# A change to a kernel

A Trainium2 kernel in raw Bass. Each change is traced through the code before it is run; then its result is given, and at the end why.

## The inputs

From the reference program:

~~~python
kernel_name = 'mk_gnn_ffn_d2_gnn_r8_99e1e2'
~~~

The reference program's inputs, by name, type and shape:

~~~text
x: float32 [1250, 512]
src: int32 [20000]
dst: int32 [20000]
L0_gnn_W: float32 [512, 1536]
L0_ffn_gate_w: float32 [512, 8]
L0_ffn_w1: float32 [8, 512, 256]
L0_ffn_w2: float32 [8, 256, 256]
L0_ffn_w3: float32 [8, 256, 512]
L0_ffn_n1: float32 [8, 256]
L0_ffn_n2: float32 [8, 256]
L1_gnn_W: float32 [512, 512]
L1_gnn_b: float32 [512]
L1_gnn_gamma: float32 [512]
L1_gnn_beta: float32 [512]
L1_ffn_w_gating: float32 [512, 6]
L1_ffn_gamma: float32 [512]
L1_ffn_w1: float32 [6, 512, 256]
L1_ffn_w2: float32 [6, 256, 512]
~~~

## The kernel

This version passes the check below. Parts that the changes do not touch are left out, as marked.

~~~python
import math
from contextlib import ExitStack
import concourse.bass as bass
from concourse import mybir
F32 = mybir.dt.float32
BF16 = mybir.dt.bfloat16
I32 = mybir.dt.int32
U32 = mybir.dt.uint32
U16 = mybir.dt.uint16
ALU = mybir.AluOpType
ACT = mybir.ActivationFunctionType
X_AXIS = mybir.AxisListType.X
N, E = 1250, 20000
P, T = 125, 10
D, C = 512, 4
HEADS, DH = 8, 64
# ... lines 17 to 29 left out
TM = 128
E0, H0, K0 = 8, 256, 2
MT0 = (K0 * N + E0 * (TM - 1)) // TM
E1, H1 = 6, 256
MT1 = (N + E1 * (TM - 1)) // TM
LANES = 3
LN_EPS, RMS_EPS, GATE_EPS = 1e-5, 1e-6, 1e-9
# ... lines 37 to 40 left out
KPIECES = ((0, 417), (417, 834), (834, N))
PAIRS = HEADS // 2
# ... lines 43 to 50 stand in the diff
def gnn_moe_kernel(nc, x, src, dst, L0_gnn_W, L0_ffn_gate_w, L0_ffn_w1, L0_ffn_w2, L0_ffn_w3,
                   L0_ffn_n1, L0_ffn_n2, L1_gnn_W, L1_gnn_b, L1_gnn_gamma, L1_gnn_beta,
# ... lines 53 to 61 stand in the diff
            return ctx.enter_context(nc.sbuf_tensor(name, shape, dt))
        def sem(name):
            return ctx.enter_context(nc.semaphore(name))
        X = sb("X", [P, T, D])
        XN = sb("XN", [P, T, D])
        XT = sb("XT", [128, C, N])
        R_W = sb("R_W", [128, 6144])
        R_B = sb("R_B", [128, 22500])
        R_A = sb("R_A", [128, 7680])
# ... lines 71 to 93 left out
        zero_rows = R_B[:, 17000:17512]
# ... lines 95 to 99 left out
        N1B = R_W[:, 0:2048]
        N2B = R_W[:, 2048:4096]
# ... lines 102 to 106 left out
        rowsA, rowsAT, hid1, norm1, norm1T = (ring(0, 512, 3), ring(1536, 512, 2), ring(2560, 256, 2),
                                              ring(3072, 256, 3), ring(3840, 256, 2))
        hid2, norm2, norm2T, madeA = ring(4352, 256, 2), ring(4864, 256, 2), ring(5376, 256, 2), ring(5888, 512, 3)
# ... lines 110 to 123 left out
        rows = [R_A[0:P, D * n:D * n + D] if n < 12 else R_B[0:P, D * (n - 12):D * (n - 12) + D]
                for n in range(K0 * T)]
        count_rows = [R_B[0:P, 14308 + N * k:14308 + N * k + N] for k in range(5)]
        ident = sb("ident", [128, 128])
# ... lines 128 to 144 left out
        mv = sb("mv", [128, T, 2])
        rstd = sb("rstd", [128, T])
        half_pow = sb("half_pow", [128, T])
        before = sb("before", [128, 128])
        ones = sb("ones", [128, 128])
        gate_w = sb("gate_w", [128, C, 8])
        logits = R_A[0:P, 6900:6980].rearrange("p (a b) -> p a b", a=10)
        top = R_A[0:P, 6980:7060].rearrange("p (a b) -> p a b", a=10)
        top_i = R_A[0:P, 7060:7140].bitcast(U32).rearrange("p (a b) -> p a b", a=10)
        pick = R_A[0:P, 7140:7160].rearrange("p (a b) -> p a b", a=10)
        iota8 = sb("iota8", [P, 8])
        iotaT = sb("iotaT", [1, MT0])
        mask = R_A[0:P, 7160:7400].rearrange("p (a b c) -> p a b c", a=3, b=10)
        place = R_A[0:128, 7400:7480].rearrange("p (a b) -> p a b", a=10)
        cnt = sb("cnt", [128, 5, 8])
        cnt_i = sb("cnt_i", [128, 8], I32)
        owner = R_B[0:1, 12288:12288 + 8 * MT0].rearrange("p (t e) -> p t e", e=8)
        owner_f = sb("owner_f", [1, MT0])
        owner_i = sb("owner_i", [1, MT0], I32)
        slot_f = sb("slot_f", [P, 2, T])
        slot = sb("slot", [P, 2, T], I32)
        gates = sb("gates", [P, 4, T])
        sq = [R_B[:, 12544 + H0 * k:12544 + H0 * k + H0] for k in range(LANES)]
        ssum = sb("ssum", [128, LANES])
        rms = sb("rms", [128, LANES])
# ... lines 170 to 176 stand in the diff
            packed_out unpacked_out ct_made ln_made ln_masked
            ct_turned ct_moved counts_out0 counts_out1
            dve_chain ln_stat ln_rstd xn_made xt_turned xt_moved
# ... lines 180 to 186 stand in the diff
            hg_stat hg_rstd hg_shift hg_gelu
            unit_rms xg_made gate1_in w1b_in w2b_in gam_in log1_made g1_step g1_exp rank1_made deg_out_made
# ... lines 189 to 191 left out
        s = {n: sem(n) for n in names.split()}
        rows_in = [sem(f"rows_in{k}") for k in range(T)]
# ... lines 194 to 199 stand in the diff
        logs_out = [s["logs_out0"], s["logs_out1"]]
        xs_in = [s["xs_in0"], s["xs_in1"], s["xs_in2"]]
        y_out = [s["y_out0"], s["y_out1"], s["y_out2"]]
        G0 = MT0 // LANES
        @block.sync
        def _(sp):
# ... lines 206 to 208 left out
            sp.dma_start(X[112:P, :, :], x_rows[112:P]).then_inc(S("x_in"), 16)
            for k in range(5):
                sp.dma_start(X[0:112, 2 * k:2 * k + 2, :], x_rows[0:112, 2 * k:2 * k + 2, :])\
                  .then_inc(count_rows_in[k], 16)
            for part, done in ((1, S("w_in")), (0, S("wq_in")), (2, S("wq_in"))):
                sp.dma_start(Wqkv[:, :, part * D:part * D + D],
                             L0_gnn_W[:, part * D:part * D + D].rearrange("(c p) n -> p c n", c=C)).then_inc(done, 16)
            def move(dest, source, done):
                for a, z in SHARES:
                    sp.dma_start(dest[a:z], source[a:z]).then_inc(done, 16)
# ... lines 219 to 228 stand in the diff
                move(logs_d[:, b * P:b * P + P].rearrange("(i p) d -> p i d", p=P), ln_stage[b % 2], logs_out[b % 2])
            def load_logs(i):
                if i > 1:
                    sp.wait_ge(S("z_made"), 6 * PAIRS * (i - 1))
                move(LNB[i % 2], logs_d[i * P:i * P + P, :], logs_in[i % 2])
            for done in logs_out:
                sp.wait_ge(done, 16 * T)
            load_logs(0)
# ... lines 237 to 243 stand in the diff
                move(count_rows[i % 5], counts_d[i * P:i * P + P, :], count_rows_in[i % 5])
            load_logs(2)
            load_logs(3)
            sp.wait_ge(S("deg_out_made"), T)
            for e in range(E0):
                sp.dma_start(W3E[:, e, :].rearrange("p (c n) -> p c n", c=2),
# ... lines 250 to 264 stand in the diff
                    if wait is not None:
                        sp.wait_ge(turned, wait)
                    sp.dma_start(xs[k][:, :], slots[bass.ds(t * TM, TM), :]).then_inc(ins[k], 16)
                def store(t, k, g):
                    sp.wait_ge(moved, g * LANES + k + 1)
                    sp.dma_start(made[bass.ds(t * TM, TM), :], ys[k][:, :]).then_inc(outs[k], 16)
# ... lines 271 to 276 left out
                        store(g * LANES + k, k, g)
                if meanwhile is not None:
# ... lines 279 to 297 stand in the diff
                if t == 4:
                    load_counts()
# ... lines 300 to 303 left out
            sp.wait_ge(S("y_made"), MT0)
            sp.wait_ge(rows_in[T - 1], 16 * K0)
            move(CS_C, counts_d[2 * C * P:N, :].rearrange("(i p) d -> p i d", p=P), S("counts_in2"))
            for v, dest in ((L1_gnn_b, BIAS), (L1_gnn_gamma, GAMMA), (L1_gnn_beta, BETA)):
                sp.dma_start(dest, v.partition_broadcast(128)).then_inc(S("vec_in"), 16)
            sp.wait_ge(S("agg_made"), 1)
            for e in range(E1):
# ... lines 311 to 317 stand in the diff
            for e in range(E1):
                sp.dma_start(W2B[:, e, :].rearrange("p (c n) -> p c n", c=2),
                             L1_ffn_w2[e].rearrange("(c p) n -> p c n", c=2)).then_inc(S("w2b_in"), 16)
            sp.wait_ge(S("rows1_out"), 16 * T)
            mix_loads(slots1_d, made1_d, MT1 // LANES, xs_in, S("z_turned"), y_out, S("yy_moved"))
            for i in range(T):
# ... lines 324 to 330 stand in the diff
            pe.wait_ge(S("idx_step"), 5)
# ... lines 332 to 344 left out
            def count_tile(k, first, last):
                pe.matmul(bank(0, P, 512), oh_dst[:, k, :], oh_src[:, k, 0:512], start=first, stop=last,
                          skip_group_check=True)
# ... lines 348 to 435 left out
            def route(i, n_exp):
                for c in range(C):
                    ins = pe.matmul(bank(2, P, n_exp, 8 * i), XT[:, c, i * P:i * P + P],
                                    gate_w[:, c, 0:n_exp], start=c == 0, stop=c == C - 1,
                                    skip_group_check=True)
                return ins
            def row_turner(made0, n0, source, n_exp=0):
                def turn_row(i):
# ... lines 444 to 449 left out
                    if n_exp and i:
                        pe.wait_ge(S("xt_moved"), n0 + i)
                        route(i - 1, n_exp)
                return turn_row
            def turn_rows(made0, n0, source, n_exp=0):
                turn_row = row_turner(made0, n0, source, n_exp)
                for i in range(T):
                    turn_row(i)
            pe.wait_ge(S("ct_moved"), 3 * T)
            pe.wait_ge(S("qkv_moved"), 32)
# ... lines 460 to 467 stand in the diff
            def scores(u, thirds):
                i, j = u // PAIRS, u % PAIRS
                for t in thirds:
                    a, z = KPIECES[t]
                    g = 3 * u + t
                    for h in range(2):
                        r = DH * h
                        above_zero(pe, S("z_made"), 2 * (g - 2) + h + 1 if g > 1 else 0)
                        pe.matmul(bank(2 * h + g % 2, P, z - a), QT[r:r + DH, j, i * P:i * P + P],
                                  KT[r:r + DH, j, a:z], start=True, stop=True).then_inc(S("s_made"), 1)
            def turn_weights(u):
                for b in range(BLOCKS):
                    n = ring_at(u, b)
                    release_ring(n - 3)
                    for k in range(4):
                        h, kt = (4 * b + k) // T, (4 * b + k) % T
                        pe.wait_ge(S("p_made"), 2 * u + h + 1)
                        ins = pe.transpose(bank(4 + n % 3, P, P, k * P), SC[u % 2][h][:, kt * P:kt * P + P],
                                           ident[0:P, 0:P])
                    ins.then_inc(S("p_turned"), 1)
            def weigh_values(u):
# ... lines 489 to 494 stand in the diff
                    for h in range(2):
# ... lines 496 to 499 left out
                ins.then_inc(S("o_made"), 1)
            def turn_output(u):
                pe.wait_ge(S("ot_moved"), u + 1)
                above_zero(pe, S("x_added"), 2 * u)
                pe.transpose(bank(7, P, 128, 256), OT[u % 2], ident[:, :]).then_inc(S("ot_turned"), 1)
            scores(0, (0, 1, 2))
# ... lines 506 to 533 stand in the diff
                for c in range(n):
                    ins = pe.transpose(bank(bk, 128, rows_, c * rows_), source[:, c * 128:c * 128 + 128],
# ... lines 536 to 664 left out
        def _(act):
# ... lines 666 to 690 left out
            def move_projected(n):
                b = bank(5 + n % 3)
                act.wait_ge(S("qkv_made"), n + 1)
                if n < 24:
                    part, j, (a, z) = 1 - n // 12, n % 4, PIECES[n // 4 % 3]
                    act.activation((KT if part else QT)[:, j, a:z], b[:, 0:z - a], ACT.Copy,
                                   scale=1.0 if part else DH ** -0.5).then_inc(S("qkv_moved"), 1)
# ... lines 698 to 738 left out
            def row_mover(n0):
                def move_row(i):
                    act.wait_ge(S("xt_turned"), n0 + i + 1)
                    act.activation(XT[:, :, i * P:i * P + P],
# ... lines 743 to 752 stand in the diff
                               scale=-1.0, accum_out=den[:, 2 * (u % 2) + h:2 * (u % 2) + h + 1])\
                   .then_inc(S("p_made"), 1)
            def move_block(u, b):
                act.wait_ge(S("p_turned"), BLOCKS * u + b + 1)
                above_zero(act, S("o_made"), u - 1)
# ... lines 758 to 763 stand in the diff
                act.activation(OT[u % 2], bank(7, 128, P), ACT.Copy).then_inc(S("ot_moved"), 1)
            move_projected(32)
# ... lines 766 to 782 stand in the diff
                act.wait_ge(S("xs_turned"), t + 1)
                above_zero(act, S("h1_made"), t - 1)
                act.activation(rowsAT[t % 2], bank(t % 2), ACT.Copy).then_inc(S("xs_moved"), 1)
            def first_gelu(t):
                act.wait_ge(S("h1_made"), t + 1)
                above_zero(act, S("n1_made"), t - 1)
                act.activation(hid1[t % 2], bank(2, TM, H0), ACT.Gelu).then_inc(S("g1_made"), 1)
# ... lines 790 to 851 left out
        def _(pool):
            c = [0]
            def link(ins):
                c[0] += 1
                ins.then_inc(S("pool_chain"), 1)
                pool.wait_ge(S("pool_chain"), c[0])
# ... lines 858 to 862 left out
            link(pool.iota(tile_off[:, :], [[P, T]], base=0, channel_multiplier=0,
                           allow_small_or_imprecise_dtypes=True))
# ... lines 865 to 868 left out
            pool.iota(span_tmp[:, 0, :], [[1, 2], [2, 80]], base=0, channel_multiplier=0,
                      allow_small_or_imprecise_dtypes=True)
            pool.iota(span_tmp[:, 1, :], [[1, 2], [2, 80]], base=int(BIG), channel_multiplier=0,
# ... lines 872 to 885 stand in the diff
                link(pool.tensor_scalar(r, mv[0:P, i, 1:2], 1.0, LN_EPS, ALU.mult, ALU.add))
                if scale is None:
                    pool.tensor_tensor(r, r, half_pow[0:P, 0:1], ALU.pow).then_inc(made, 1)
                else:
                    link(pool.tensor_tensor(r, r, half_pow[0:P, 0:1], ALU.pow))
# ... lines 891 to 904 stand in the diff
            pool.tensor_tensor(inv_in[:, :], inv_in[:, :], half_pow[0:P, :], ALU.pow)
            pool.tensor_tensor(inv_out[:, :], inv_out[:, :], half_pow[0:P, :], ALU.pow).then_inc(S("degi_made"), 1)
            def inverse_rms(k, squares, n, made):
                pool.wait_ge(squares, n)
                pool.tensor_tensor(rms[:, k:k + 1], ssum[:, k:k + 1], half_pow[:, 0:1], ALU.pow).then_inc(made, 1)
# ... lines 910 to 914 left out
            for k in range(LANES):
                pool.wait_ge(y_out[k], 16 * (MT0 // LANES))
            pool.wait_ge(S("y_made"), MT0)
            for i in range(T + 4):
                if i > 3:
                    n = i - 4
                    rstd_tile(S("ln_stat"), 2 * T + n + 1, n, inv_out[:, n:n + 1], S("ln_rstd"))
                for k in range(K0 if i < T else 0):
                    pool.indirect_dma_start(rows[K0 * i + k], None, made0_d,
                                            bass.IndirectOffsetOnAxis(ap=slot[:, k, i:i + 1], axis=0))\
                        .then_inc(rows_in[i], 16)
# ... lines 926 to 932 stand in the diff
                pool.tensor_tensor(q, q, half_pow[0:P, 0:1], ALU.pow).then_inc(S("unit_rms"), 1)
# ... lines 934 to 951 left out
        def _(dve):
            c = [0]
            def link(ins):
                c[0] += 1
                ins.then_inc(S("dve_chain"), 1)
                dve.wait_ge(S("dve_chain"), c[0])
# ... lines 958 to 996 left out
            link(dve.tensor_reduce(ctl_f[:, T:T + 1], bank(7, 1, T, 336), X_AXIS, ALU.min))
            dve.tensor_copy(ctl[:, 0:T + 1], ctl_f[:, 0:T + 1]).then_inc(S("ctl_ready"), 1)
# ... lines 999 to 1014 stand in the diff
                    dve.wait_ge(S("x_in"), 16)
                if i % 2 == 0:
                    dve.wait_ge(count_rows_in[i // 2], 16)
                c[0] += 1
                summed[i] = c[0]
                dve.bn_stats(stats[0:P, i, :], X[:, i, :]).then_inc(S("dve_chain"), 1)
            def first_moments(i):
                dve.wait_ge(S("dve_chain"), summed[i])
                dve.bn_aggr(mv[0:P, i, :], stats[0:P, i, :]).then_inc(S("ln_stat"), 1)
# ... lines 1024 to 1136 left out
            def inverse_den(u):
# ... lines 1138 to 1142 left out
                dve.scalar_tensor_tensor(rden[:, two], neg_max[:, two], -0.1 * NEG, rden[:, two],
                                         ALU.is_lt, ALU.mult).then_inc(S("rden_made"), 1)
            def add_output(u):
                i, j = u // PAIRS, u % PAIRS
                dve.wait_ge(S("ot_turned"), u + 1)
                dve.wait_ge(S("rden_made"), 2 * u + 2)
                for h in range(2):
                    xa = X[:, i, (2 * j + h) * DH:(2 * j + h) * DH + DH]
# ... lines 1151 to 1156 stand in the diff
                   .then_inc(S("deg_out_made"), 1)
            for done in counts_out:
# ... lines 1159 to 1185 stand in the diff
                link(ins)
# ... lines 1187 to 1210 stand in the diff
                for i in range(1, T):
                    link(dve.tensor_tensor(place[:, i, :], place[:, i - 1, :], tot[:, i - 1, :], ALU.add))
                link(dve.tensor_tensor(cnt[:, 0, :], place[:, T - 1, :], tot[:, T - 1, :], ALU.add))
                link(dve.tensor_scalar(cnt_i[:, :], cnt[:, 0, :], float(TM - 1), None, ALU.add))
                link(dve.tensor_scalar(cnt_i[:, :], cnt_i[:, :], 7, None, ALU.logical_shift_right))
                link(dve.tensor_copy(cnt[:, 1, :], cnt_i[:, :]))
                link(dve.memset(cnt[:, 4, :], 1.0))
                link(dve.tensor_tensor_scan(cnt[:, 2, :], cnt[:, 4, :], cnt[:, 1, :], 0.0, ALU.mult, ALU.add))
                link(dve.tensor_tensor(cnt[:, 3, :], cnt[:, 2, :], cnt[:, 1, :], ALU.subtract))
                link(dve.tensor_scalar(cnt[:, 3, :], cnt[:, 3, :], float(TM), None, ALU.mult))
                link(dve.tensor_tensor(place[0:P, :, :], place[0:P, :, :],
                                       bank(3, P, 8 * T).rearrange("p (i e) -> p i e", e=8), ALU.add))
                link(dve.tensor_tensor(place[0:P, :, :], place[0:P, :, :],
                                       cnt[0:P, 3:4, :].to_broadcast([P, T, 8]), ALU.add))
                for k, m in enumerate(masks):
                    link(dve.tensor_tensor(logits[:, :, :], m, place[0:P, :, :], ALU.mult))
                    link(dve.tensor_reduce(slot_f[:, k, :], logits[:, :, :], X_AXIS, ALU.add))
                    link(dve.tensor_copy(slot[:, k, :], slot_f[:, k, :]))
                link(dve.tensor_tensor(owner[:, 0:tiles, :], iotaT[:, 0:tiles].unsqueeze(2).to_broadcast([1, tiles, 8]),
                                       cnt[0:1, 2:3, :].to_broadcast([1, tiles, 8]), ALU.is_ge))
                link(dve.tensor_reduce(owner_f[:, 0:tiles], owner[:, 0:tiles, :], X_AXIS, ALU.add))
# ... lines 1232 to 1239 stand in the diff
                hidden_of[t] = dve.value_load(owner_i[0:1, t:t + 1], min_val=0, max_val=E0 - 1) * H0
                dve.wait_ge(S("g1_made"), t + 1)
# ... lines 1242 to 1277 left out
            def add_rows(i, n, gate, nth):
                dve.scalar_tensor_tensor(X[:, i, :], rows[n], gate, X[:, i, :],
# ... lines 1280 to 1286 stand in the diff
                dve.wait_ge(rows_in[i], 16 * K0)
                for k in range(K0):
# ... lines 1289 to 1302 left out
            def scale_shift(j):
# ... lines 1304 to 1307 left out
                dve.scalar_tensor_tensor(HG[j % 3], HG[j % 3], rstd[0:P, j:j + 1], BETA[0:P, :],
                                         ALU.mult, ALU.add).then_inc(S("hg_shift"), 1)
            def add_layer(j):
                dve.wait_ge(S("hg_gelu"), j + 1)
# ... lines 1312 to 1318 stand in the diff
                dve.wait_ge(S("unit_rms"), j + 1)
                dve.wait_ge(S("xn_made"), 2 * T + j + 1)
# ... lines 1321 to 1323 left out
                dve.scalar_tensor_tensor(XN[:, j, :], XM[j], inv_out[:, j:j + 1], GAM1[0:P, :],
                                         ALU.mult, ALU.mult).then_inc(S("xg_made"), 1)
# ... lines 1326 to 1381 left out
def kernel(**inputs):
# ... lines 1383 to 1388 left out
    for name in _INS:
        a = _np.ascontiguousarray(inputs[name])
        arrays[f"in_{name}_dram"] = a
        args.append(nc.dram_tensor(f"in_{name}_dram", a.shape, _mybir.dt.from_np(a.dtype), kind="ExternalInput").ap())
    for i, (shape, dtype) in enumerate(_OUTS):
        dt = _mybir.dt.from_np(_np.dtype(dtype))
        args.append(nc.dram_tensor(f"out_{i}_dram", shape, dt, kind="ExternalOutput").ap())
# ... lines 1396 to 1398 left out
~~~

## The check

Each version is built for the chip and then run in the instruction-level simulator with its race detector on. The run must end, and the outputs must be finite and agree with the reference within bounds. A version can fail by a data race, a semaphore race, a deadlock, NaN or inf, wrong values, a read of memory that it has not written, or a refusal by the build. The simulator fills memory that was never written with NaN and refuses most reads of bytes that still belong to an earlier tile.

## Change 1, to the kernel above

~~~diff
--- before.py
+++ after.py
@@ -43,8 +43,21 @@
 UNITS = T * PAIRS
 BLOCKS = 5
 ACT_BLOCKS, DVE_BLOCKS = (0, 1, 3), (2, 4)
+CAP = 1280
+ZEROED = E0 * CAP // TM + MT0 - K0 * N // TM
+STATS_AT, ROWS_AT, LOGITS_AT, RANKS_AT = 5, 6, 7, 8
+RING = []
+for _u in range(UNITS):
+    RING += [(_u, _b) for _b in range(BLOCKS)]
+    if _u >= ROWS_AT and (_u - ROWS_AT) % PAIRS == 0:
+        RING.append(("row", (_u - ROWS_AT) // PAIRS))
+RING.append(("row", T - 1))
+RING_AT = {entry: n for n, entry in enumerate(RING)}
 def ring_at(u, b):
-    return BLOCKS * u + b
+    return RING_AT[(u, b)]
+def tile_at(u, first):
+    i = (u - first) // PAIRS
+    return i if u >= first and (u - first) % PAIRS == 0 and i < T else None
 def above_zero(eng, sem, value):
     if not (isinstance(value, int) and value <= 0):
         eng.wait_ge(sem, value)
@@ -53,9 +66,9 @@
                    L1_ffn_w_gating, L1_ffn_gamma, L1_ffn_w1, L1_ffn_w2, out):
     counts_d = nc.dram_tensor("counts_d", (N, N), F32).ap()
     logs_d = nc.dram_tensor("logs_d", (N, N), F32).ap()
-    slots0_d = nc.dram_tensor("slots0_d", (MT0 * TM, D), F32).ap()
+    slots0_d = nc.dram_tensor("slots0_d", (ZEROED * TM, D), F32).ap()
     slots1_d = nc.dram_tensor("slots1_d", (MT1 * TM, D), F32).ap()
-    made0_d = nc.dram_tensor("made0_d", (MT0 * TM, D), F32).ap()
+    made0_d = nc.dram_tensor("made0_d", (ZEROED * TM, D), F32).ap()
     made1_d = nc.dram_tensor("made1_d", (MT1 * TM, D), F32).ap()
     with ExitStack() as ctx:
         def sb(name, shape, dt=F32):
@@ -170,7 +183,11 @@
         ps = ctx.enter_context(nc.psum_tensor("ps", [128, 8 * 512], F32))
         def bank(b, rows=128, cols=512, off=0):
             return ps[0:rows, 512 * b + off:512 * b + off + cols]
-        normed = [XN[:, i, :] for i in range(T)]
+        XR = [R_A[0:P, 5000 + D * k:5000 + D * k + D] for k in range(3)]
+        counted = sb("counted", [126, 2, 8])
+        work = sb("work", [P, 2, 8])
+        base_f = sb("base_f", [1, MT0])
+        base_i = sb("base_i", [1, MT0], I32)
         names = """x_in edges_in w_in wq_in wg_in consts zero_made zeros_out
             idx_step idx_turned span_step diag_made span_sums ctl_sums ctl_ready
             win_made hot slots_free gen_win gen_hot gen_free gen_step
@@ -180,7 +197,8 @@
             qkv_made qkv_moved s_made z_made p_made p_turned pt_moved_a pt_moved_v o_made ot_moved ot_turned
             rden_made x_added x_stored
             gate_in w1e_in w2e_in w3e_in nrm_in log_made mask_made rank_made gen_fold
-            slot_made gate_step gate_exp rows_out xs_in0 xs_in1 xs_in2 xs_turned xs_moved h1_made g1_made
+            picked rank_taken count_made rows_out0 rows_out1 rows_out2
+            slot_made gate_step gate_exp xs_in0 xs_in1 xs_in2 xs_turned xs_moved h1_made g1_made
             ss_made rms_made n1_made h1_turned h1_moved h2_made g2_made ss2_made
             rms2_made h2_scaled n2_made h2_turned h2_moved y_made y_moved y_out0 y_out1 y_out2
             counts_in0 counts_in1 counts_in2 logs_out0 logs_out1 vec_in hs_made agg_made agt_moved hg_made hg_biased
@@ -194,6 +212,7 @@
         def S(n):
             return s[n]
         block = ctx.enter_context(nc.Block())
+        rows_out = [s["rows_out0"], s["rows_out1"], s["rows_out2"]]
         count_rows_in = [sem(f"count_rows_in{k}") for k in range(5)]
         logs_in = [sem("logs_in0"), sem("logs_in1")]
         counts_out = [s["counts_out0"], s["counts_out1"]]
@@ -219,10 +238,12 @@
             sp.dma_start(gate_w[:, :, :], L0_ffn_gate_w.rearrange("(c p) n -> p c n", c=C)).then_inc(S("gate_in"), 16)
             sp.wait_ge(S("zero_made"), 1)
             sp.wait_ge(S("wq_in"), 32)
-            for d, n in ((slots0_d, MT0), (slots1_d, MT1)):
-                sp.dma_start(d.rearrange("(t p) d -> p t d", p=TM),
-                             zero_rows.unsqueeze(1).to_broadcast([TM, n, D])).then_inc(S("zeros_out"), 16)
+            def zero_tiles(d, a, z):
+                sp.dma_start(d[a * TM:z * TM, :].rearrange("(t p) d -> p t d", p=TM),
+                             zero_rows.unsqueeze(1).to_broadcast([TM, z - a, D])).then_inc(S("zeros_out"), 16)
+            zero_tiles(slots1_d, 0, MT1)
             for b in range(T):
+                zero_tiles(slots0_d, 9 * b, min(9 * b + 9, ZEROED))
                 sp.wait_ge(S("ct_moved"), 3 * b + 3)
                 move(counts_d[:, b * P:b * P + P].rearrange("(i p) d -> p i d", p=P), stage[b % 2], counts_out[b % 2])
                 sp.wait_ge(S("ln_masked"), b + 1)
@@ -237,7 +258,7 @@
             load_logs(1)
             for done in counts_out:
                 sp.wait_ge(done, 16 * T)
-            sp.wait_ge(S("zeros_out"), 32)
+            sp.wait_ge(S("zeros_out"), 16 * (T + 1))
             for i in range(T):
                 if i > 4:
                     sp.wait_ge(S("deg_out_made"), i - 4)
@@ -250,15 +271,18 @@
                              L0_ffn_w3[e].rearrange("(c p) n -> p c n", c=2)).then_inc(S("w3e_in"), 16)
             for i in range(4, T):
                 load_logs(i)
-            sp.wait_ge(S("x_added"), T * HEADS)
+            sp.wait_ge(S("s_made"), 6 * UNITS)
             for e in range(E0):
                 sp.dma_start(W1E[:, e, :].rearrange("p (c n) -> p c n", c=C),
                              L0_ffn_w1[e].rearrange("(c p) n -> p c n", c=C)).then_inc(S("w1e_in"), 16)
-            for n_, dest in ((L0_ffn_n1, N1B), (L0_ffn_n2, N2B)):
-                sp.dma_start(dest, n_.rearrange("e h -> (e h)").partition_broadcast(128)).then_inc(S("nrm_in"), 16)
+            sp.wait_ge(S("z_made"), 6 * UNITS)
             for e in range(E0):
                 sp.dma_start(W2E[:, e, :].rearrange("p (c n) -> p c n", c=2),
                              L0_ffn_w2[e].rearrange("(c p) n -> p c n", c=2)).then_inc(S("w2e_in"), 16)
+            sp.wait_ge(S("o_made"), UNITS)
+            for n_, dest in ((L0_ffn_n1, N1B), (L0_ffn_n2, N2B)):
+                sp.dma_start(dest, n_.rearrange("e h -> (e h)").partition_broadcast(128)).then_inc(S("nrm_in"), 16)
+            sp.wait_ge(S("ot_turned"), UNITS)
             sp.dma_start(WG, L1_gnn_W.rearrange("(c p) n -> p c n", c=C)).then_inc(S("wg_in"), 16)
             def mix_loads(slots, made, groups, ins, turned, outs, moved, meanwhile=None):
                 def load(t, k, wait):
@@ -279,19 +303,23 @@
                     meanwhile()
                 for k in range(LANES):
                     store((groups - 1) * LANES + k, k, groups - 1)
-            sp.wait_ge(S("log_made"), 1)
+            sp.wait_ge(S("log_made"), T)
             for done in counts_out:
                 sp.wait_ge(done, 16 * T)
             move(CS_A, counts_d[0:C * P, :].rearrange("(i p) d -> p i d", p=P), S("counts_in0"))
-            sp.wait_ge(S("rows_out"), 16 * K0 * T)
+            sp.wait_ge(S("slot_made"), 1)
+            for k in range(3):
+                sp.wait_ge(rows_out[k], 16 * K0 * len(range(k, T, 3)))
+            base = {}
             def load_counts():
                 move(CS_B, counts_d[C * P:2 * C * P, :].rearrange("(i p) d -> p i d", p=P), S("counts_in1"))
             def load_rows0(t):
                 above_zero(sp, S("xs_turned"), t - 2)
-                sp.dma_start(rowsA[t % 3], slots0_d[t * TM:t * TM + TM, :]).then_inc(xs_in[t % 3], 16)
+                base[t] = sp.value_load(base_i[0:1, t:t + 1], min_val=0, max_val=(ZEROED - 1) * TM)
+                sp.dma_start(rowsA[t % 3], slots0_d[bass.ds(base[t], TM), :]).then_inc(xs_in[t % 3], 16)
             def store_rows0(t):
                 sp.wait_ge(S("y_moved"), t + 1)
-                sp.dma_start(made0_d[t * TM:t * TM + TM, :], madeA[t % 3]).then_inc(y_out[t % 3], 16)
+                sp.dma_start(made0_d[bass.ds(base[t], TM), :], madeA[t % 3]).then_inc(y_out[t % 3], 16)
             for t in range(MT0 + 2):
                 if t < MT0:
                     load_rows0(t)
@@ -311,7 +339,6 @@
                 sp.dma_start(W1B[:, e, :].rearrange("p (c n) -> p c n", c=C),
                              L1_ffn_w1[e].rearrange("(c p) n -> p c n", c=C)).then_inc(S("w1b_in"), 16)
             sp.dma_start(GAM1, L1_ffn_gamma.partition_broadcast(128)).then_inc(S("gam_in"), 16)
-            sp.wait_ge(S("log_made"), 1)
             sp.dma_start(gate_w[:, :, 0:E1], L1_ffn_w_gating.rearrange("(c p) n -> p c n", c=C))\
               .then_inc(S("gate1_in"), 16)
             sp.wait_ge(S("agg_made"), 3 * C)
@@ -324,7 +351,7 @@
                 sp.wait_ge(S("x_stored"), i + 1)
                 move(out[P * i:P * i + P, :], X[:, i, :], S("out_done"))
             sp.wait_ge(S("out_done"), 32 * T)
-            sp.wait_ge(S("zeros_out"), 32)
+            sp.wait_ge(S("zeros_out"), 16 * (T + 1))
         @block.tensor
         def _(pe):
             pe.wait_ge(S("consts"), 1)
@@ -460,8 +487,10 @@
             def release_ring(n):
                 if n < 0:
                     return
-                u, b = n // BLOCKS, n % BLOCKS
-                if b in ACT_BLOCKS:
+                u, b = RING[n]
+                if u == "row":
+                    pe.wait_ge(S("xt_moved"), T + b + 1)
+                elif b in ACT_BLOCKS:
                     pe.wait_ge(S("pt_moved_a"), 3 * u + ACT_BLOCKS.index(b) + 1)
                 else:
                     pe.wait_ge(S("pt_moved_v"), 2 * u + DVE_BLOCKS.index(b) + 1)
@@ -489,6 +518,10 @@
                 j = u % PAIRS
                 above_zero(pe, S("ot_moved"), u)
                 above_zero(pe, S("x_added"), 2 * u)
+                if tile_at(u + 1, LOGITS_AT) is not None:
+                    pe.wait_ge(S("picked"), tile_at(u + 1, LOGITS_AT) + 1)
+                if tile_at(u + 1, RANKS_AT) is not None:
+                    pe.wait_ge(S("rank_taken"), tile_at(u + 1, RANKS_AT) + 1)
                 for b in range(BLOCKS):
                     release_ring(ring_at(u, b))
                 for kt in range(T):
@@ -506,28 +539,51 @@
             for n in range(32, 34):
                 project(n)
             pe.wait_ge(S("qkv_moved"), 34)
-            for u in range(UNITS + 2):
+            def turn_normed_row(i):
+                n = RING_AT[("row", i)]
+                release_ring(n - 3)
+                pe.wait_ge(S("xn_made"), T + i + 1)
+                for c in range(C):
+                    ins = pe.transpose(bank(4 + n % 3, 128, P, c * P), XR[i % 3][:, c * 128:c * 128 + 128],
+                                       ident[0:P, 0:P])
+                ins.then_inc(S("xt_turned"), 1)
+            def route_tile(i):
+                if i == 0:
+                    pe.wait_ge(S("gate_in"), 16)
+                pe.wait_ge(S("xt_moved"), T + i + 1)
+                for c in range(C):
+                    ins = pe.matmul(bank(7, P, E0, 128), XT[:, c, i * P:i * P + P], gate_w[:, c, 0:E0],
+                                    start=c == 0, stop=c == C - 1, skip_group_check=True)
+                ins.then_inc(S("log_made"), 1)
+            def rank_tile(i):
+                pe.wait_ge(S("mask_made"), i + 1)
+                pe.matmul(bank(7, 126, 8, 136), before[0:126, 0:126], counted[:, i % 2, :], start=True, stop=True,
+                          skip_group_check=True).then_inc(S("rank_made"), 1)
+            for u in range(UNITS - PAIRS + RANKS_AT + 1):
                 if u + 1 < UNITS:
                     scores(u + 1, (0, 1))
-                if u >= 2:
+                if 2 <= u < UNITS + 2:
                     turn_output(u - 2)
+                if tile_at(u, LOGITS_AT) is not None:
+                    route_tile(tile_at(u, LOGITS_AT))
+                if tile_at(u, RANKS_AT) is not None:
+                    rank_tile(tile_at(u, RANKS_AT))
                 if u < UNITS:
                     turn_weights(u)
+                if tile_at(u, ROWS_AT) is not None:
+                    turn_normed_row(tile_at(u, ROWS_AT))
                 if u + 1 < UNITS:
                     scores(u + 1, (2,))
                 if 1 <= u <= UNITS:
                     weigh_values(u - 1)
-            pe.wait_ge(S("x_added"), T * HEADS)
             def rank(mask_sem, mask_v, m, made):
                 pe.wait_ge(mask_sem, mask_v)
                 pe.matmul(bank(3, P, 8 * T), before[0:P, 0:P], m, start=True, stop=True)
                 pe.matmul(bank(3, 128, 8 * T, 128), ones[0:P, :], m, start=True, stop=True,
                           skip_group_check=True).then_inc(made, 1)
-            pe.wait_ge(S("gate_in"), 16)
-            turn_rows(T, T, normed, E0)
-            pe.wait_ge(S("xt_moved"), 2 * T)
-            route(T - 1, E0).then_inc(S("log_made"), 1)
-            rank(S("mask_made"), 3, mask[:, 2, :, :].rearrange("p i e -> p (i e)"), S("rank_made"))
+            pe.wait_ge(S("rank_taken"), T)
+            pe.matmul(bank(6, 1, 8), ident[0:126, 125:126], counted[:, T % 2, :], start=True, stop=True)\
+              .then_inc(S("count_made"), 1)
             pe.wait_ge(S("slot_made"), 1)
             pe.wait_ge(S("w1e_in"), 16 * E0)
             def turn_lane(k, bk, source, n, turned, rows_=TM):
@@ -743,10 +799,6 @@
                                    bank(i % 2, 128, C * P).rearrange("p (c n) -> p c n", c=C), ACT.Copy)\
                        .then_inc(S("xt_moved"), 1)
                 return move_row
-            def move_rows(n0):
-                move_row = row_mover(n0)
-                for i in range(T):
-                    move_row(i)
             def exponential(u, h):
                 act.wait_ge(S("z_made"), 6 * u + 5 + h)
                 act.activation(SC[u % 2][h], SC[u % 2][h], ACT.Exp, bias=neg_max[:, 2 * (u % 2) + h:2 * (u % 2) + h + 1],
@@ -758,6 +810,12 @@
                 act.activation(PT[u % 2][:, 4 * b:4 * b + 4, :],
                                bank(4 + ring_at(u, b) % 3, P, 4 * P).rearrange("p (i n) -> p i n", n=P),
                                ACT.Copy).then_inc(S("pt_moved_a"), 1)
+            def move_normed_row(i):
+                n = RING_AT[("row", i)]
+                act.wait_ge(S("xt_turned"), T + i + 1)
+                act.activation(XT[:, :, i * P:i * P + P],
+                               bank(4 + n % 3, 128, C * P).rearrange("p (c n) -> p c n", c=C), ACT.Copy)\
+                   .then_inc(S("xt_moved"), 1)
             def move_output(u):
                 act.wait_ge(S("o_made"), u + 1)
                 above_zero(act, S("ot_turned"), u - 1)
@@ -766,17 +824,18 @@
             exponential(0, 0)
             exponential(0, 1)
             move_projected(33)
-            for u in range(UNITS + 1):
+            for u in range(UNITS - PAIRS + ROWS_AT + 1):
                 if u < UNITS:
                     for b in ACT_BLOCKS:
                         move_block(u, b)
+                if tile_at(u, ROWS_AT) is not None:
+                    move_normed_row(tile_at(u, ROWS_AT))
                 if u + 1 < UNITS:
                     exponential(u + 1, 0)
-                if u >= 1:
+                if 1 <= u <= UNITS:
                     move_output(u - 1)
                 if u + 1 < UNITS:
                     exponential(u + 1, 1)
-            move_rows(T)
             act.wait_ge(S("gate_step"), 1)
             act.activation(gates[:, 0, :], gates[:, 0, :], ACT.Exp).then_inc(S("gate_exp"), 1)
             def move_tile(t):
@@ -872,14 +931,14 @@
                       allow_small_or_imprecise_dtypes=True)
             link(pool.iota(spans[:, 0:2], [[P, 2]], base=0, channel_multiplier=P,
                            allow_small_or_imprecise_dtypes=True))
-            pool.affine_select(out=before[:, :], in_=ones[:, :], compare_op=ALU.is_gt, fill=0.0, base=0,
-                               pattern=[[1, 128]], channel_multiplier=-1)
+            link(pool.affine_select(out=before[:, :], in_=ones[:, :], compare_op=ALU.is_gt, fill=0.0, base=0,
+                                    pattern=[[1, 128]], channel_multiplier=-1))
+            pool.affine_select(out=before[:, :], in_=before[:, :], compare_op=ALU.not_equal, fill=1.0, base=-125,
+                               pattern=[[0, 128]], channel_multiplier=1)
+            link(pool.iota(counted[:, 0, :], [[CAP, 8]], base=0, channel_multiplier=0,
+                           allow_small_or_imprecise_dtypes=True))
             pool.affine_select(out=ident[:, :], in_=ident[:, :], compare_op=ALU.not_equal, fill=1.0, base=0,
                                pattern=[[-1, 128]], channel_multiplier=1).then_inc(S("consts"), 1)
-            def rstd_all(waited, n, eps, made):
-                pool.wait_ge(waited, n)
-                link(pool.tensor_scalar(rstd[0:P, :], mv[0:P, :, 1], 1.0, eps, ALU.mult, ALU.add))
-                pool.tensor_tensor(rstd[0:P, :], rstd[0:P, :], half_pow[0:P, :], ALU.pow).then_inc(made, 1)
             def rstd_tile(waited, n, i, scale, made):
                 r = rstd[0:P, i:i + 1]
                 pool.wait_ge(waited, n)
@@ -891,14 +950,31 @@
                     pool.tensor_tensor(r, r, scale, ALU.mult).then_inc(made, 1)
             for i in range(T):
                 rstd_tile(S("ln_stat"), i + 1, i, None, S("ln_rstd"))
-            rstd_all(S("ln_stat"), 2 * T, LN_EPS, S("ln_rstd"))
-            pool.wait_ge(S("slot_made"), 1)
-            pool.wait_ge(S("zeros_out"), 32)
-            pool.wait_ge(S("xn_made"), 2 * T)
-            for k in range(K0):
-                for i in range(T):
+            def masks_of(i):
+                pool.wait_ge(S("picked"), i + 1)
+                above_zero(pool, S("rank_taken"), i)
+                for k in range(K0):
+                    ins = pool.tensor_scalar(mask[:, k, i, :], iota8[:, :], pick[:, i, k:k + 1], None, ALU.is_equal)
+                link(ins)
+                pool.tensor_tensor(counted[0:P, i % 2, :], mask[:, 0, i, :], mask[:, 1, i, :], ALU.add)\
+                    .then_inc(S("mask_made"), 1)
+            def slots_for(i):
+                pool.wait_ge(S("rank_taken"), i + 1)
+                for k in range(K0):
+                    ins = pool.tensor_tensor(work[:, k, :], mask[:, k, i, :], counted[0:P, (i + 1) % 2, :], ALU.mult)
+                link(ins)
+                link(pool.tensor_tensor(work[:, :, 0:4], work[:, :, 0:4], work[:, :, 4:8], ALU.add))
+                link(pool.tensor_tensor(work[:, :, 0:2], work[:, :, 0:2], work[:, :, 2:4], ALU.add))
+                link(pool.tensor_tensor(slot[:, :, i:i + 1], work[:, :, 0:1], work[:, :, 1:2], ALU.add))
+                if i == 0:
+                    pool.wait_ge(S("zeros_out"), 16 * (T + 1))
+                for k in range(K0):
                     pool.indirect_dma_start(slots0_d, bass.IndirectOffsetOnAxis(ap=slot[:, k, i:i + 1], axis=0),
-                                            XN[:, i, :], None).then_inc(S("rows_out"), 16)
+                                            XR[i % 3], None).then_inc(rows_out[i % 3], 16)
+            for i in range(T):
+                rstd_tile(S("ln_stat"), T + i + 1, i, None, S("ln_rstd"))
+                masks_of(i)
+                slots_for(i)
             pool.wait_ge(S("deg_out_made"), T)
             link(pool.tensor_scalar(inv_in[:, :], deg_in[:, :], 1.0, None, ALU.max))
             link(pool.tensor_scalar(inv_out[:, :], deg_out[:, :], 1.0, None, ALU.max))
@@ -926,7 +1002,7 @@
             def next_norms(j):
                 rstd_tile(S("ln_stat"), 3 * T + j + 1, j, None, S("ln_rstd"))
                 r, q = rstd[0:P, j:j + 1], inv_out[:, j:j + 1]
-                pool.wait_ge(S("ln_rstd"), T + 1 + T + j + 1)
+                pool.wait_ge(S("ln_rstd"), 3 * T + j + 1)
                 link(pool.tensor_tensor(q, mv[0:P, j, 1:2], r, ALU.mult))
                 link(pool.tensor_tensor(q, q, r, ALU.mult))
                 link(pool.tensor_scalar(q, q, 1.0, LN_EPS, ALU.mult, ALU.add))
@@ -999,16 +1075,6 @@
             def row_stats(source, i):
                 link(dve.bn_stats(stats[0:P, i, :], source[:, i, :]))
                 dve.bn_aggr(mv[0:P, i, :], stats[0:P, i, :]).then_inc(S("ln_stat"), 1)
-            def layer_norm_rows(n, source, scale=None):
-                dve.wait_ge(S("ln_rstd"), n)
-                for i in range(T):
-                    if scale is None:
-                        dve.tensor_scalar(XN[:, i, :], source[:, i, :], mv[0:P, i, 0:1], rstd[0:P, i:i + 1],
-                                          ALU.subtract, ALU.mult).then_inc(S("xn_made"), 1)
-                    else:
-                        link(dve.tensor_scalar(XN[:, i, :], source[:, i, :], mv[0:P, i, 0:1], rstd[0:P, i:i + 1],
-                                               ALU.subtract, ALU.mult))
-                        scale(i)
             summed = {}
             def first_stats(i):
                 if i == 0:
@@ -1151,6 +1217,38 @@
                     dve.scalar_tensor_tensor(xa, bank(7, P, DH, 256 + h * DH),
                                              rden[:, 2 * (u % 2) + h:2 * (u % 2) + h + 1], xa,
                                              ALU.mult, ALU.add).then_inc(S("x_added"), 1)
+            def normed_row(i):
+                dve.wait_ge(S("ln_rstd"), T + i + 1)
+                above_zero(dve, rows_out[i % 3], 16 * K0 * (i // 3))
+                dve.tensor_scalar(XR[i % 3], X[:, i, :], mv[0:P, i, 0:1], rstd[0:P, i:i + 1],
+                                  ALU.subtract, ALU.mult).then_inc(S("xn_made"), 1)
+            def pick_two(i):
+                link(dve.tensor_copy(logits[:, i, :], bank(7, P, E0, 128)))
+                link(dve.max(top[:, i, :], logits[:, i, :]))
+                link(dve.max_index(top_i[:, i, :], top[:, i, :], logits[:, i, :]))
+                dve.tensor_copy(pick[:, i, :], top_i[:, i, 0:2]).then_inc(S("picked"), 1)
+            def take_ranks(i):
+                dve.tensor_copy(counted[:, (i + 1) % 2, :], bank(7, 126, 8, 136)).then_inc(S("rank_taken"), 1)
+            def take_counts():
+                dve.wait_ge(S("count_made"), 1)
+                link(dve.tensor_scalar(cnt_i[0:1, :], bank(6, 1, 8), float(TM - 1), None, ALU.add))
+                link(dve.tensor_scalar(cnt_i[0:1, :], cnt_i[0:1, :], 7, None, ALU.logical_shift_right))
+                link(dve.tensor_copy(cnt[0:1, 0, :], cnt_i[0:1, :]))
+                link(dve.scalar_tensor_tensor(cnt[0:1, 1, :], iota8[0:1, :], -float(CAP // TM), cnt[0:1, 0, :],
+                                              ALU.mult, ALU.add))
+                link(dve.memset(cnt[0:1, 4, :], 1.0))
+                link(dve.tensor_tensor_scan(cnt[0:1, 2, :], cnt[0:1, 4, :], cnt[0:1, 1, :], 0.0, ALU.mult, ALU.add))
+                link(dve.tensor_scalar(cnt[0:1, 3, :], cnt[0:1, 1, :], -float(TM), float(CAP), ALU.mult, ALU.add))
+                link(dve.tensor_tensor(owner, iotaT[:, :].unsqueeze(2).to_broadcast([1, MT0, 8]),
+                                       cnt[0:1, 2:3, :].to_broadcast([1, MT0, 8]), ALU.is_ge))
+                link(dve.tensor_reduce(owner_f[:, :], owner, X_AXIS, ALU.add))
+                link(dve.tensor_scalar(owner_f[:, :], owner_f[:, :], float(E0 - 1), None, ALU.min))
+                link(dve.tensor_copy(owner_i[:, :], owner_f[:, :]))
+                link(dve.tensor_tensor(owner, owner, cnt[0:1, 3:4, :].to_broadcast([1, MT0, 8]), ALU.mult))
+                link(dve.tensor_reduce(base_f[:, :], owner, X_AXIS, ALU.add))
+                link(dve.scalar_tensor_tensor(base_f[:, :], iotaT[:, :], float(TM), base_f[:, :], ALU.mult, ALU.add))
+                dve.tensor_copy(base_i[:, :], base_f[:, :]).then_inc(S("slot_made"), 1)
+                dve.wait_ge(S("slot_made"), 1)
             def out_degree(i):
                 dve.wait_ge(count_rows_in[i % 5], 32 * (i // 5) + 48)
                 dve.tensor_reduce(deg_out[:, i:i + 1], count_rows[i % 5], X_AXIS, ALU.add)\
@@ -1159,27 +1257,42 @@
                 dve.wait_ge(done, 16 * T)
             for t in range(3):
                 negate_scores(0, t)
-            for u in range(UNITS + 2):
+            for u in range(UNITS - PAIRS + RANKS_AT + 1):
                 if u + 1 < UNITS:
                     negate_scores(u + 1, 0)
                     negate_scores(u + 1, 1)
                 if u < UNITS:
                     move_block(u, DVE_BLOCKS[0])
-                if u >= 2:
+                if tile_at(u, LOGITS_AT) is not None:
+                    dve.wait_ge(S("log_made"), tile_at(u, LOGITS_AT) + 1)
+                if tile_at(u, RANKS_AT) is not None:
+                    dve.wait_ge(S("rank_made"), tile_at(u, RANKS_AT) + 1)
+                if 2 <= u < UNITS + 2:
                     add_output(u - 2)
+                if tile_at(u, STATS_AT) is not None:
+                    dve.wait_ge(S("x_added"), 2 * (u - 1))
+                    row_stats(X, tile_at(u, STATS_AT))
+                if tile_at(u, ROWS_AT) is not None:
+                    normed_row(tile_at(u, ROWS_AT))
+                if tile_at(u, LOGITS_AT) is not None:
+                    pick_two(tile_at(u, LOGITS_AT))
+                if tile_at(u, RANKS_AT) is not None:
+                    take_ranks(tile_at(u, RANKS_AT))
                 if u < UNITS:
                     inverse_den(u)
                 if u + 1 < UNITS:
                     negate_scores(u + 1, 2)
                 if u < UNITS:
                     move_block(u, DVE_BLOCKS[1])
-                if u < T:
-                    out_degree(u)
-                elif u % PAIRS == 2 and u >= T + PAIRS:
-                    for i in (range(u // PAIRS) if u == T + PAIRS else (u // PAIRS - 1,)):
-                        dve.wait_ge(S("x_added"), (i + 1) * HEADS)
-                        row_stats(X, i)
-            dve.wait_ge(S("x_added"), T * HEADS)
+                if u % 2 == 0 and u < 2 * T:
+                    out_degree(u // 2)
+            take_counts()
+            iota_b = iota8[:, :].unsqueeze(1).to_broadcast([P, T, 8])
+            dve.tensor_tensor(gates[:, 0, :], top[:, :, 1], top[:, :, 0], ALU.subtract).then_inc(S("gate_step"), 1)
+            dve.wait_ge(S("gate_exp"), 1)
+            link(dve.tensor_scalar(gates[:, 1, :], gates[:, 0, :], 1.0, None, ALU.add))
+            link(dve.reciprocal(gates[:, 2, :], gates[:, 1, :]))
+            link(dve.tensor_tensor(gates[:, 3, :], gates[:, 0, :], gates[:, 2, :], ALU.mult))
             def two_best():
                 for i in range(T):
                     ins = dve.max(top[:, i, :], logits[:, i, :])
@@ -1187,24 +1300,6 @@
                 for i in range(T):
                     ins = dve.max_index(top_i[:, i, :], top[:, i, :], logits[:, i, :])
                 link(ins)
-            row_stats(X, T - 1)
-            layer_norm_rows(T + 1, X)
-            dve.wait_ge(S("log_made"), 1)
-            link(dve.tensor_copy(logits[:, :, :], bank(2, P, 8 * T).rearrange("p (i e) -> p i e", e=8)))
-            two_best()
-            link(dve.tensor_copy(pick[:, :, :], top_i[:, :, 0:2]))
-            dve.tensor_tensor(gates[:, 0, :], top[:, :, 1], top[:, :, 0], ALU.subtract).then_inc(S("gate_step"), 1)
-            iota_b = iota8[:, :].unsqueeze(1).to_broadcast([P, T, 8])
-            for k in range(K0):
-                dve.tensor_tensor(mask[:, k, :, :], iota_b, pick[:, :, k:k + 1].to_broadcast([P, T, 8]),
-                                  ALU.is_equal).then_inc(S("mask_made"), 1)
-            dve.wait_ge(S("mask_made"), 2)
-            dve.tensor_tensor(mask[:, 2, :, :], mask[:, 0, :, :], mask[:, 1, :, :], ALU.add)\
-               .then_inc(S("mask_made"), 1)
-            dve.wait_ge(S("gate_exp"), 1)
-            link(dve.tensor_scalar(gates[:, 1, :], gates[:, 0, :], 1.0, None, ALU.add))
-            link(dve.reciprocal(gates[:, 2, :], gates[:, 1, :]))
-            link(dve.tensor_tensor(gates[:, 3, :], gates[:, 0, :], gates[:, 2, :], ALU.mult))
             def slots_of(masks, tiles, experts, made):
                 tot = bank(3, 128, 8 * T, 128).rearrange("p (i e) -> p i e", e=8)
                 link(dve.memset(place[:, 0, :], 0.0))
@@ -1232,8 +1327,6 @@
                 link(dve.tensor_scalar(owner_f[:, 0:tiles], owner_f[:, 0:tiles], float(experts - 1), None, ALU.min))
                 dve.tensor_copy(owner_i[:, 0:tiles], owner_f[:, 0:tiles]).then_inc(made, 1)
                 dve.wait_ge(made, 1)
-            dve.wait_ge(S("rank_made"), 1)
-            slots_of([mask[:, 0, :, :], mask[:, 1, :, :]], MT0, E0, S("slot_made"))
             dve.wait_ge(S("nrm_in"), 32)
             hidden_of = {}
             def first_squares(t):
@@ -1280,7 +1373,7 @@
                                          ALU.mult, ALU.add).then_inc(S("rows_added"), 1)
                 dve.wait_ge(S("rows_added"), nth)
             def rows_over_root(i):
-                dve.wait_ge(S("ln_rstd"), T + 1 + i + 1)
+                dve.wait_ge(S("ln_rstd"), 2 * T + i + 1)
                 dve.tensor_scalar(HS[i], X[:, i, :], mv[0:P, i, 0:1], rstd[0:P, i:i + 1],
                                   ALU.subtract, ALU.mult).then_inc(S("hs_made"), 1)
             for i in range(T):
@@ -1312,7 +1405,7 @@
                 link(dve.tensor_tensor(X[:, j, :], X[:, j, :], HG[j % 3], ALU.add))
                 row_stats(X, j)
             def unit_rows(j):
-                dve.wait_ge(S("ln_rstd"), T + 1 + T + j + 1)
+                dve.wait_ge(S("ln_rstd"), 3 * T + j + 1)
                 dve.tensor_scalar(XM[j], X[:, j, :], mv[0:P, j, 0:1], rstd[0:P, j:j + 1],
                                   ALU.subtract, ALU.mult).then_inc(S("xn_made"), 1)
             def scaled_rows(j):
~~~

### Trace

1. Hunks in order.
   - Constants: CAP 1280; stage offsets 5/6/7/8; RING with "row" entries in PSUM banks 4-6; `tile_at`.
   - slots0_d and made0_d grow to ZEROED tiles.
   - XR (three buffers, R_A columns 5000:6536) replaces `normed`; new counted, work, base_f, base_i. New semaphores picked, rank_taken, count_made, rows_out0-2.
   - Sync: zeroing split into T+1 DMAs; zeros_out waits become 16*(T+1); W1E, W2E, N1B/N2B and WG waits loosened; rows0 addresses come from base_i.
   - PE: `release_ring` knows rows; bank 7 gains columns 128:136 (logits) and 136:144 (ranks); loop runs to u=44; a count matmul goes to bank 6.
   - ACT: `move_normed_row`; loop runs to u=42.
   - Pool: `before` row 125, counted seed, masks, slots and scatters per tile.
   - DVE: stats, rows, picks and ranks inside the unit loop; `take_counts`; `out_degree` moves to every second unit; ln_rstd targets shift.

2. RING. Rows enter after units 6, 10, ..., 38 as tiles 0..8, and tile 9 is appended. `tile_at(42, 6)` = 9. PE ends at 40-4+8 = 44, where `tile_at(44, 8)` = 9; ACT ends at 42. Row 0 follows (6,4), so it releases (6,2), a DVE block moved before `normed_row(0)`. All ten rows are turned and moved once.

3. Does PE write bank 7 while DVE or ACT reads it? At u=7 PE issues `turn_output(5)`, which waits ot_moved 6 and x_added 10, then `route_tile(0)`. DVE waits log_made 1 before `add_output(5)`, so its read starts after the route matmuls. `weigh_values(6)` then waits picked 1 and x_added 12. At u=8 the same shape holds with rank_made and rank_taken. At u=43 xt_moved 20 traces back through xn_made and ln_rstd to stats that waited x_added 80. The printed accesses are ordered. The Trainium skill's PSUM page says `first_mm` clears bits and not data, so logits beside unread output lose nothing.

4. Can XR be overwritten early? `above_zero(dve, rows_out[i % 3], 16 * K0 * (i // 3))`: for i=3 it is 32, both scatters of tile 0; for i=9 it is 96, tiles 0, 3, 6. PE's transposes of tile 0 lie before those scatters through xt_moved, log_made, mask_made and rank_taken. WAR is closed. What else occupies R_A 5000:6536 during attention is in left-out definitions.

5. Stats: at u=5 DVE waits x_added 8 after `add_output(3)`, so all eight heads of tile 0 are in; at u=41 it waits 80. ln_stat 11..20 feed ln_rstd 11..20, and the later targets 2T+i+1 and 3T+j+1 follow from 20 instead of 11. Counts agree.

6. Ranks: `counted[:, 0, :]` row 125 starts at CAP*e on Pool, before `consts`. Row 125 of `before` is filled with 1 and column 125 copies the totals forward. `take_ranks(i)` rewrites the other half whole, including row 125; the next mask add touches rows 0:125 only. At the end `counted[:, 0, :]` holds the totals, matching `T % 2` = 0. The sums hold.

7. Does the moved `out_degree` still feed the sync queue in time? Before, it ran at u=0..9. Now `if u % 2 == 0 and u < 2 * T: out_degree(u // 2)` runs at the end of u=0, 2, 4, ..., 18. deg_out_made is therefore 1 after u=0, 2 after u=2, 3 after u=4, 4 after u=6, 5 after u=8.
   The sync queue is unchanged here: `load_logs(0)`, `load_logs(1)`, then `for i in range(T)` with `if i > 4: sp.wait_ge(S("deg_out_made"), i - 4)`, then `load_logs(2)`, `load_logs(3)`, `sp.wait_ge(S("deg_out_made"), T)`, W3E, and only then logs 4..9.
   - i=5 waits 1, i=6 waits 2, i=7 waits 3, i=8 waits 4 (met at the end of u=6), i=9 waits 5, met only at the end of u=8.
   - `load_logs(2)` stands behind i=9 on the same queue.

8. When does DVE need log tile 2? Units 8..11 have i = 8 // PAIRS = 2. At u=7 DVE begins with `negate_scores(u + 1, 0)`, unit 8. The body is left out, but `load_logs(i)` guards LNB with `z_made >= 6 * PAIRS * (i - 1)`: 24 for i=2, units 0..3 finished. That guard makes the z_made instructions the readers of LNB, four units per tile. Unit 8 therefore needs the second load of logs_in[0].
   The cycle: DVE at u=7 needs `load_logs(2)`; sync needs deg_out_made 5 before it; that needs DVE to reach the end of u=8. Before the change, the fifth `out_degree` ran at u=4, three units ahead of need, so the old spacing broke the cycle.

9. Could another path deliver it? No other printed DMA increments logs_in, and no other printed instruction increments deg_out_made. A second instance lies behind: `load_logs(4)` waits for deg_out_made 10, the end of u=18, while unit 16 is negated at u=15. Both orders are fixed by engine queues, so no timing avoids them.

10. Remaining places. Zero DMAs count 1+10, 16*11 = 176, matching every waiter; ZEROED = 80+MT0-156 = 87 (MT0 = 3516//128 = 27, so 80+27-156 would be negative) needs recounting.

11. Correction to step 10: K0*N//TM = 2500//128 = 19, so ZEROED = 80+27-19 = 88. Ten chunks of 9 end at min(90, 88) = 88, the last being 81:88, none empty. The loosened weight waits depend on left-out region definitions, but they are reached later than u=7.

12. Weighing: bank 7, XR and ranks close on printed waits. The wait cycle between `out_degree` and `load_logs(2)` holds on every schedule and is met early, before any routed row reaches a layer output. If `negate_scores` lacked its wait, a race on LNB would replace it, but the double-buffered logs_in semaphores point to a wait. The forecast is a stop with DVE waiting on logs_in and sync on deg_out_made.

Verdict before the run: it deadlocks (chance of passing: 3 in 100).

### Result

The version was refused by the build.

~~~text
AssertionError: tensor_tensor on nc.gpsimd: an integer add needs in0, in1 and out of one dtype, got dt.float32, dt.float32 and dt.int32 (neuron-cc: NCC_EBIR028 "Integer TensorTensor operation add requires matching dtypes for all operands"); convert first, or use nc.vector.tensor_tensor
  line 1489, in kernel: gnn_moe_kernel(nc, *args)
  line 910, in gnn_moe_kernel: @block.gpsimd
  line 977, in _: slots_for(i)
  line 968, in slots_for: link(pool.tensor_tensor(slot[:, :, i:i + 1], work[:, :, 0:1], work[:, :, 1:2], ALU.add))
~~~

## Trying a fix

The build refuses `slots_for`, line 968: the Pool add reads two float32 columns of `work` and writes `slot`, which is I32. The added line `link(pool.tensor_tensor(slot[:, :, i:i + 1], work[:, :, 0:1], work[:, :, 1:2], ALU.add))` set it off. A repair adds within float32 `work`, then converts by a linked copy before the scatters; moving the add to DVE would need more semaphores. No other printed Pool `tensor_tensor` writes an integer tile.

The refusal came before any run, so steps 7 to 9's cycle is untested. `load_logs(2)` follows the wait for `deg_out_made` 5, now met after u=8, while unit 8 is negated at u=7; `load_logs(4)` follows 10, now u=18, while unit 16 comes at u=15. That `negate_scores` waits for the logs is likely. Restoring `out_degree` at u=0..9 meets both in time.

~~~diff
--- before.py
+++ after.py
@@ -966,5 +966,6 @@
                 link(pool.tensor_tensor(work[:, :, 0:4], work[:, :, 0:4], work[:, :, 4:8], ALU.add))
                 link(pool.tensor_tensor(work[:, :, 0:2], work[:, :, 0:2], work[:, :, 2:4], ALU.add))
-                link(pool.tensor_tensor(slot[:, :, i:i + 1], work[:, :, 0:1], work[:, :, 1:2], ALU.add))
+                link(pool.tensor_tensor(work[:, :, 0:1], work[:, :, 0:1], work[:, :, 1:2], ALU.add))
+                link(pool.tensor_copy(slot[:, :, i:i + 1], work[:, :, 0:1]))
                 if i == 0:
                     pool.wait_ge(S("zeros_out"), 16 * (T + 1))
@@ -1285,6 +1286,6 @@
                 if u < UNITS:
                     move_block(u, DVE_BLOCKS[1])
-                if u % 2 == 0 and u < 2 * T:
-                    out_degree(u // 2)
+                if u < T:
+                    out_degree(u)
             take_counts()
             iota_b = iota8[:, :].unsqueeze(1).to_broadcast([P, T, 8])
~~~

The last add is all float32, and slot numbers below 88 * 128 = 11264 convert exactly. The copy is linked, so the scatters read finished indices. The fifth and tenth `out_degree` now end u=4 and u=9, ahead of units 8 and 16. No space is added. What remains is what the refusal hid: left-out users of R_A 5000:6536 and of the logits columns, the earlier weight loads, and the register-held row addresses on sync. Passing is somewhat likelier than not. Chance of passing: 66 in 100.

The patched version passed the check.

The run confirms that the build accepts the float32 add with its linked copy, and that the check passes; the patched version was not run on a chip. This cures the fault. The `out_degree` hunk rests on a guess at the left-out body of `negate_scores`, and no run tested it alone. It gives up the spread of `out_degree` over every second unit; moving `load_logs(2)` and `load_logs(4)` earlier on the sync queue is another place to break the cycle.

## Why change 1 failed

The deciding rule comes from the message: an integer add on gpsimd needs one dtype for both inputs and the output. The int32 output alone brought the rule into force, since the two folds before it, F32 throughout, did not stop the build. The Trainium skill's GPSIMD page describes the exact integer add for inputs and output all of one 32-bit integer dtype.

Before the change these lines were protected by a conversion of their own: `dve.tensor_copy(slot[:, k, :], slot_f[:, k, :])` made `slot` on DVE, so Pool never made such an add.

On a chip. The build refuses this version, so no program exists and nothing reaches a chip.

The trace in hindsight. Step 6 is right about the sums but left a gap: it closed the rank arithmetic and never took up the adds of `slots_for`. The printed `slot = sb("slot", [P, 2, T], I32)` beside `work`, F32 by the default of `sb`, showed the mix.

The deadlock of steps 7 to 9 was never run by itself, because the refusal came first and the patched version changed the spacing too. The counts of `deg_out_made` in step 7 recount correctly, and the cycle remains likely rather than shown, since the wait in `negate_scores` is left out. Step 12 forecast a stop on logs_in and deg_out_made and never weighed a refusal, which comes before any wait; that forecast was wrong, though the verdict that the version fails was right. Step 10's 156 and 87 were false; step 11's 19 and 88 are right.

To carry over. When a change moves arithmetic to gpsimd, write the dtype of every operand and of the output beside each `tensor_tensor` add; an integer add whose two inputs and output are not all of one dtype, such as float32 inputs with an int32 output, is refused by the build, before any ordering question arises.
